# Attention stage: score bound for choosing the per-row maximum path, and the SHORT-window step tables on PE, ACT and DVE

A Trainium2 kernel in raw Bass, reviewed for correctness before it was run.

## The reference

~~~python
import numpy as np
import jax
import jax.numpy as jnp
def _softmax(x, axis=-1):
    return jax.nn.softmax(x, axis=axis)
def _gelu(x):
    return jax.nn.gelu(x, approximate=True)
def _silu(x):
    return jax.nn.silu(x)
def _sigmoid(x):
    return jax.nn.sigmoid(x)
def _layernorm(x, axis=-1, eps=1e-05):
    m = jnp.mean(x, axis=axis, keepdims=True)
    v = jnp.var(x, axis=axis, keepdims=True)
    return (x - m) / jnp.sqrt(v + eps)
def _scatter_add(tgt, idx, src, axis=0):
    return tgt.at[idx].add(src)
def _segment_sum(src, seg, n):
    return jax.ops.segment_sum(src, seg, n)
kernel_name = 'mk_macaron_d1_jaxref_r4_b155b3'
def setup_inputs(seed: int=0):
    np.random.seed(seed)
    _w = jnp.asarray
    def _L0_attn_setup():
        import jax, jax.numpy as jnp
        import numpy as np
        E = 256
        H = 16
        D = E // H
        K = 4
        MAX_SEQ = 2048
        ROPE_BASE = 10000.0
        SCALE = D ** (-0.5)
        def rotate_half(x):
            half = x.shape[-1] // 2
            return jnp.concatenate([-x[..., half:], x[..., :half]], axis=-1)
        def _rope_cache():
            inv_freq = 1.0 / ROPE_BASE ** (jnp.arange(0, D, 2, dtype=jnp.float32) / D)
            t = jnp.arange(MAX_SEQ, dtype=jnp.float32)
            freqs = jnp.outer(t, inv_freq)
            emb = jnp.concatenate([freqs, freqs], axis=-1)
            return (jnp.cos(emb), jnp.sin(emb))
        key = jax.random.key(seed)
        ks = jax.random.split(key, 6)
        B, S = (2, 512)
        w_scale = E ** (-0.5)
        return {'x': jax.random.normal(ks[0], (B, S, E), dtype=jnp.float32), 'Wq': jax.random.normal(ks[1], (E, E), dtype=jnp.float32) * w_scale, 'Wk': jax.random.normal(ks[2], (E, E), dtype=jnp.float32) * w_scale, 'Wv': jax.random.normal(ks[3], (E, E), dtype=jnp.float32) * w_scale, 'Wr': jax.random.normal(ks[4], (E, H * K), dtype=jnp.float32) * w_scale, 'Wo': jax.random.normal(ks[5], (E, E), dtype=jnp.float32) * w_scale}
    _L0_attn_in = _L0_attn_setup()
    def _L0_ffn_setup():
        import math
        import jax, jax.numpy as jnp
        import numpy as np
        D_MODEL = 256
        NUM_EXPERTS = 8
        D_FF_EXPERT = max(64, int(D_MODEL * 4 * 0.25))
        THRESHOLD = 0.9
        CAP_FACTOR = 1.0
        INIT_STD = 0.02
        def _xmoe_route(probs):
            N, E = probs.shape
            order = jnp.argsort(-probs, axis=-1)
            p_sorted = jnp.take_along_axis(probs, order, axis=-1)
            csum = jnp.cumsum(p_sorted, axis=-1)
            reached = (csum >= THRESHOLD).at[:, -1].set(True)
            k_idx = jnp.argmax(reached, axis=-1)
            select_prefix = jnp.arange(E)[None, :] <= k_idx[:, None]
            rows = jnp.arange(N)[:, None]
            assign_mask = jnp.zeros((N, E), dtype=bool).at[rows, order].set(select_prefix)
            rank = jnp.arange(1, E + 1, dtype=probs.dtype)[None, :]
            R_sorted = jnp.where(select_prefix, p_sorted - rank, jnp.full_like(p_sorted, -1000000000.0))
            R = jnp.zeros((N, E), dtype=probs.dtype).at[rows, order].set(R_sorted)
            capacity = int(math.ceil(N / E) * CAP_FACTOR)
            C = min(capacity, N)
            tok_order = jnp.argsort(-R, axis=0)
            topC = tok_order[:C, :]
            keep = jnp.zeros((N, E), dtype=bool).at[topC, jnp.arange(E)[None, :]].set(True)
            final_mask = assign_mask & keep
            return jnp.where(final_mask, probs, jnp.zeros_like(probs))
        key = jax.random.key(seed)
        k_x, k_g, k_w1, k_w2 = jax.random.split(key, 4)
        B, T = (4, 512)
        x = jax.random.normal(k_x, (B, T, D_MODEL), dtype=jnp.float32)
        bound = 1.0 / math.sqrt(D_MODEL)
        gate_w = jax.random.uniform(k_g, (NUM_EXPERTS, D_MODEL), minval=-bound, maxval=bound, dtype=jnp.float32)
        w1 = INIT_STD * jax.random.normal(k_w1, (NUM_EXPERTS, D_FF_EXPERT, D_MODEL), dtype=jnp.float32)
        w2 = INIT_STD * jax.random.normal(k_w2, (NUM_EXPERTS, D_MODEL, D_FF_EXPERT), dtype=jnp.float32)
        return {'x': x, 'gate_w': gate_w, 'w1': w1, 'w2': w2}
    _L0_ffn_in = _L0_ffn_setup()
    _d = {'L0_attn_x': _L0_attn_in['x'], 'L0_attn_Wq': _L0_attn_in['Wq'], 'L0_attn_Wk': _L0_attn_in['Wk'], 'L0_attn_Wv': _L0_attn_in['Wv'], 'L0_attn_Wr': _L0_attn_in['Wr'], 'L0_attn_Wo': _L0_attn_in['Wo'], 'L0_ffn_gate_w': _L0_ffn_in['gate_w'], 'L0_ffn_w1': _L0_ffn_in['w1'], 'L0_ffn_w2': _L0_ffn_in['w2']}
    _x0 = _d['L0_attn_x']
    _d['L0_attn_x'] = jax.random.normal(jax.random.fold_in(jax.random.key(seed), 1), (4, 2048, 256), dtype=_x0.dtype)
    del _x0
    return _d
def reference(L0_attn_x, L0_attn_Wq, L0_attn_Wk, L0_attn_Wv, L0_attn_Wr, L0_attn_Wo, L0_ffn_gate_w, L0_ffn_w1, L0_ffn_w2):
    def _L0_attn_ref(x, Wq, Wk, Wv, Wr, Wo):
        import jax, jax.numpy as jnp
        import numpy as np
        E = 256
        H = 16
        D = E // H
        K = 4
        MAX_SEQ = 2048
        ROPE_BASE = 10000.0
        SCALE = D ** (-0.5)
        def rotate_half(x):
            half = x.shape[-1] // 2
            return jnp.concatenate([-x[..., half:], x[..., :half]], axis=-1)
        def _rope_cache():
            inv_freq = 1.0 / ROPE_BASE ** (jnp.arange(0, D, 2, dtype=jnp.float32) / D)
            t = jnp.arange(MAX_SEQ, dtype=jnp.float32)
            freqs = jnp.outer(t, inv_freq)
            emb = jnp.concatenate([freqs, freqs], axis=-1)
            return (jnp.cos(emb), jnp.sin(emb))
        B, S, _ = x.shape
        q = (x @ Wq).reshape(B, S, H, D).transpose(0, 2, 1, 3)
        k = (x @ Wk).reshape(B, S, H, D).transpose(0, 2, 1, 3)
        v = (x @ Wv).reshape(B, S, H, D).transpose(0, 2, 1, 3)
        logits = (x @ Wr).reshape(B, S, H, K).transpose(0, 2, 1, 3)
        node_probs = jax.nn.softmax(logits, axis=-1)
        expected_pos = jnp.cumsum(node_probs, axis=2) - node_probs
        cos_c, sin_c = _rope_cache()
        pos = jnp.clip(expected_pos, 0.0, MAX_SEQ - 1)
        pf = pos.astype(jnp.int32)
        pc = jnp.minimum(pf + 1, MAX_SEQ - 1)
        frac = (pos - pf.astype(pos.dtype))[..., None]
        cos = cos_c[pf] + frac * (cos_c[pc] - cos_c[pf])
        sin = sin_c[pf] + frac * (sin_c[pc] - sin_c[pf])
        cos_w = jnp.einsum('bhsk,bhskd->bhsd', node_probs, cos)
        sin_w = jnp.einsum('bhsk,bhskd->bhsd', node_probs, sin)
        q_r = q * cos_w + rotate_half(q) * sin_w
        k_r = k * cos_w + rotate_half(k) * sin_w
        node_w = jnp.einsum('bhik,bhjk->bhij', node_probs, node_probs)
        scores = jnp.einsum('bhid,bhjd->bhij', q_r, k_r) * SCALE
        scores = scores + jnp.log(node_w + 1e-08)
        causal = jnp.tril(jnp.ones((S, S), dtype=bool))
        scores = jnp.where(causal[None, None], scores, -jnp.inf)
        attn = jax.nn.softmax(scores, axis=-1)
        out = jnp.einsum('bhij,bhjd->bhid', attn, v)
        out = out.transpose(0, 2, 1, 3).reshape(B, S, E)
        return out @ Wo
    def _L0_ffn_ref(x, gate_w, w1, w2):
        import math
        import jax, jax.numpy as jnp
        import numpy as np
        D_MODEL = 256
        NUM_EXPERTS = 8
        D_FF_EXPERT = max(64, int(D_MODEL * 4 * 0.25))
        THRESHOLD = 0.9
        CAP_FACTOR = 1.0
        INIT_STD = 0.02
        def _xmoe_route(probs):
            N, E = probs.shape
            order = jnp.argsort(-probs, axis=-1)
            p_sorted = jnp.take_along_axis(probs, order, axis=-1)
            csum = jnp.cumsum(p_sorted, axis=-1)
            reached = (csum >= THRESHOLD).at[:, -1].set(True)
            k_idx = jnp.argmax(reached, axis=-1)
            select_prefix = jnp.arange(E)[None, :] <= k_idx[:, None]
            rows = jnp.arange(N)[:, None]
            assign_mask = jnp.zeros((N, E), dtype=bool).at[rows, order].set(select_prefix)
            rank = jnp.arange(1, E + 1, dtype=probs.dtype)[None, :]
            R_sorted = jnp.where(select_prefix, p_sorted - rank, jnp.full_like(p_sorted, -1000000000.0))
            R = jnp.zeros((N, E), dtype=probs.dtype).at[rows, order].set(R_sorted)
            capacity = int(math.ceil(N / E) * CAP_FACTOR)
            C = min(capacity, N)
            tok_order = jnp.argsort(-R, axis=0)
            topC = tok_order[:C, :]
            keep = jnp.zeros((N, E), dtype=bool).at[topC, jnp.arange(E)[None, :]].set(True)
            final_mask = assign_mask & keep
            return jnp.where(final_mask, probs, jnp.zeros_like(probs))
        B, T, D = x.shape
        N = B * T
        xf = x.reshape(N, D)
        probs = jax.nn.softmax(xf @ gate_w.T, axis=-1)
        scores_sel = _xmoe_route(probs)
        h = jax.nn.gelu(jnp.einsum('nd,efd->enf', xf, w1), approximate=False)
        y_e = jnp.einsum('enf,edf->end', h, w2)
        y = jnp.einsum('ne,end->nd', scores_sel, y_e)
        return y.reshape(B, T, D)
    x = L0_attn_x
    x = x + 0.5 * _L0_ffn_ref(_layernorm(x, axis=-1), L0_ffn_gate_w, L0_ffn_w1, L0_ffn_w2)
    x = x + _L0_attn_ref(_layernorm(x, axis=-1), L0_attn_Wq, L0_attn_Wk, L0_attn_Wv, L0_attn_Wr, L0_attn_Wo)
    x = x + 0.5 * _L0_ffn_ref(_layernorm(x, axis=-1), L0_ffn_gate_w, L0_ffn_w1, L0_ffn_w2)
    return x
_drawn_inputs = setup_inputs
def setup_inputs(seed=0):
    import zlib
    import numpy as np
    out = dict(_drawn_inputs(seed))
    spreads = {}
    factors = {'L0_ffn_gate_w': 4.147, 'L0_ffn_w1': 3.983, 'L0_ffn_w2': 3.862}
    for name, (base, spread) in spreads.items():
        noise = np.random.default_rng([zlib.crc32(name.encode()), seed]).standard_normal(out[name].shape)
        drawn = base * np.exp(spread * noise) if base else spread * noise
        out[name] = jnp.asarray(drawn.astype(out[name].dtype))
    for name, factor in factors.items():
        out[name] = (out[name] * factor).astype(out[name].dtype)
    return out
~~~

## The kernel before

This version passed the check below.

Parts that the change does not touch are left out, as marked.

~~~python
import concourse.bass as bass
from concourse import mybir
from contextlib import ExitStack
import numpy as np
F32 = mybir.dt.float32
BF16 = mybir.dt.bfloat16
I32 = mybir.dt.int32
ALU = mybir.AluOpType
ACT = mybir.ActivationFunctionType
AX = mybir.AxisListType
P = 128
D = 256
DK = D // P
LN_EPS = 1e-5
class Chain:
    def __init__(self, eng, sem):
        self.eng, self.sem, self.base, self.n = eng, sem, 0, 0
    def __call__(self, ins):
        self.add(ins)
        self.wait()
    def add(self, ins):
        ins.then_inc(self.sem, 1)
# ... lines 23 to 34 left out
def build_ffn(nc, name, src, dst, residual, gate_w, w1, w2, table):
    N = src.shape[0]
    T = N // P
    NE, F, _ = w1.shape
    FK = F // P
    CAP = -(-N // NE)
    J = CAP // P
    SLOT_LO = 32
    SLOT_HI = CAP // SLOT_LO
    ROW = table.shape[1]
    GT = 4
    G = T // GT
    XB = 6
    SB = 3
    EARLY = 6
    ZW = P - NE
    LANES = P // NE
    KEYS = N // LANES
    TH = 4
    THRESHOLD = 0.9
    NOT_CHOSEN = -8.0
    WHOLE = 2.0 ** 11
    UNIT = 2.0 ** -24
    ROUND = 1.5 * 2.0 ** 23
    ROUNDS = 9
    STEPS = [[3.0 ** (ROUNDS - 1 - n) * unit for n in range(ROUNDS)] for unit in (1.0, UNIT)]
    LOWEST = [NOT_CHOSEN * WHOLE, -0.5 / WHOLE]
    FIRST = 2
    MOVES = 16 * NE
    assert (T, NE, DK, FK, SLOT_HI, KEYS) == (64, 8, 2, 2, 32, 512)
    assert 3 ** ROUNDS > -LOWEST[0] and 3 ** ROUNDS > (1 / WHOLE - LOWEST[1]) / UNIT
    with ExitStack() as ctx:
        def sb(n, shape, dt=F32):
            return ctx.enter_context(nc.sbuf_tensor(f"{name}_{n}", shape, dt))
        def sem(n):
            return ctx.enter_context(nc.semaphore(f"{name}_{n}"))
        pair = [ctx.enter_context(nc.psum_tensor(f"{name}_pair{i}", [P, 2, 512], F32)) for i in range(2)]
        bank = [ctx.enter_context(nc.psum_tensor(f"{name}_bank{i}", [P, 512], F32)) for i in range(4)]
# ... lines 73 to 127 left out
        PK = SLOT_LO * T // 2
# ... lines 129 to 156 left out
        GATE_TURNED, LOGITS_COPIED, EXPED = 1, (2, 4), (3, 5)
        SHIFTED, ORDER_READY, SCORE_READY = (1, 2), 3, 4
        CANDS_READY, COUNTED = SCORE_READY, EXPED[1]
        TURNED = (G // 2 + 4, G + 3)
        TV, GV = T // 2, G // 2
# ... lines 162 to 207 left out
        with nc.Block() as block:
# ... lines 209 to 312 left out
            def _(act):
# ... lines 314 to 316 left out
                def root(g):
                    act.wait_ge(var_ready, g + 1)
                    act.activation(std[g % SB][:, :], var[g % SB][:, :], ACT.Sqrt).then_inc(std_ready, 1)
                def normalise(g):
                    act.wait_ge(rstd_ready, g + 1)
                    for t in range(1, GT):
# ... lines 323 to 337 left out
                for g in range(G):
                    if g + 1 < G:
                        root(g + 1)
                    normalise(g)
                    if g >= 1:
                        turn(g - 1)
# ... lines 344 to 384 left out
            def _(dve):
                ch = Chain(dve, dve_step)
                def statistics(g):
                    q = g % SB
                    dve.wait_ge(x_loaded[g % XB], g // XB * 16 + 16)
# ... lines 390 to 406 left out
                for g in range(2):
                    statistics(g)
                for g in range(G):
                    if g + 2 < G:
                        statistics(g + 2)
                    scale(g)
                def by_t(a):
# ... lines 414 to 469 left out
                def search(h):
                    for n in range(ROUNDS):
# ... lines 472 to 478 left out
                        dve.wait_ge(dve_stage, CANDS_READY + at + 1)
                        with nc.allow_low_precision("whole numbers from -256 to 256 are exact"):
                            dve.tensor_scalar(hit[0][:, :], key_part[h][:, :], cand[:, 0:1], -KEYS / 2.0, ALU.is_ge, ALU.add,
                                              accum_out=count[0][:, :]).then_inc(to_sum, 1)
# ... lines 483 to 689 left out
                            n = 2 * s + f
                            if e >= 1 or n >= 2:
                                pe.wait_ge(h_ready, e * 4 + n - 1)
                            for k in range(DK):
                                last = pe.matmul(bank[n % 2][:, :], w1T[q][:, k, f * P:(f + 1) * P],
                                                 xeT[:, k, s * 512:(s + 1) * 512], start=(k == 0), stop=(k == DK - 1))
                            last.then_inc(h_ps, 1)
                    def output(s):
                        if e == 0 and s == 0:
                            pe.wait_ge(slot_score_ready, 1)
                        for j in range(s * J // 2, (s + 1) * J // 2):
                            pe.wait_ge(h_ready, e * 4 + 2 * s + 2)
                            if e >= 1 or j >= 2:
                                pe.wait_ge(y_ready, e * J + j - 1)
                            for f in range(FK):
                                last = pe.matmul(bank[2 + j % 2][:, 0:D], hT[:, f, j * P:(j + 1) * P],
                                                 w2T[q][:, f, :], start=(f == 0), stop=(f == FK - 1))
                            last.then_inc(y_ps, 1)
                    turn_rows(0)
                    pe.wait_ge(idx_hi_ready, min(e + 2, NE))
                    hidden(0)
                    turn_rows(1)
                    output(0)
                    hidden(1)
                    output(1)
                for q in range(2):
                    slots(q)
                sum_totals(1, FIRST, NE)
                for e in range(NE):
                    expert(e)
                    if e + 2 < NE:
                        slots(e + 2)
def build_attention(nc, x, Wq, Wk, Wv, Wr, Wo, q_parts, k_parts, B):
    N = x.shape[0]
    S = N // B
    TB = S // P
    T = N // P
    H, K = 16, Wr.shape[1] // 16
    HD = D // H
    NF = HD // 2
    HK = H * K
    VW = HD + 1
    EPS = 1e-8
    HALF_SCALE = HD ** -0.25
    LIMIT = 40.0
    MAX_POS = 2048 - 1
    ROPE_BASE = 10000.0
    PARTS = 3
    KQ = 6 * HD
    KS = KQ + 2
    Q_ROWS = [(0, 3, 0), (3, 2, 0), (5, 1, 0)]
    K_ROWS = [(0, 3, 0), (3, 2, 1), (5, 1, 2)]
    CH = 4
    HALF = P // 2
    NC = TB // CH
    HEADS = B * H
    G = 2
    GP = G * P
    PB = TB // G
    TP = T // G
    PHASES = [(0, 1), (2, 3)]
    LEAD = 5
    SHORT, MID, WIDE = 0, 1, 2
    N_SHORT, N_MID = 4, 7
    TAIL = TP - 4
    NK = G * HK
    NH = G * H
    NEG = -1e30
    ROUND = 1.5 * 2.0 ** 23
    PI = float(np.pi)
    TWO_PI_HI = 6.28125
    TWO_PI_LO = 2.0 * PI - TWO_PI_HI
    freq = [float(f) for f in np.float32(1.0) / np.float32(ROPE_BASE) ** (np.arange(0, HD, 2, dtype=np.float32) / HD)]
    NR = sum(1 for f in freq if f * MAX_POS > 3.0)
    assert (TB, H, K, NC, HEADS, NF, NR) == (16, 16, 4, 4, T, 8, 6) and PHASES[-1][-1] == NC - 1
    visits = []
    for b in range(B):
        for phase in PHASES:
            n = NC // (phase[-1] + 1)
            visits += [(tuple(range(b * H + h, b * H + h + n)), phase) for h in range(0, H, n)]
    V = len(visits)
    stints = [(v, e, i) for v, (heads, phase) in enumerate(visits) for e, i in enumerate(heads)]
    units, first_unit, stint_unit, end_of, pieces = [], [], [], {}, []
    for n, (v, e, i) in enumerate(stints):
        phase = visits[v][1]
        if e == 0:
            first_unit.append(len(units))
            pieces.append([(h, t, a, min(1024, (t + 1) * P - a)) for h in range(len(visits[v][0])) for c in phase
                           for t in range(CH * c, CH * c + CH) for a in range(0, (t + 1) * P, 1024)])
# ... lines 779 to 782 left out
    U = len(units)
# ... lines 784 to 808 left out
    NP = max(len(p) for p in pieces)
    NT = max(shape_of(v)[0] * shape_of(v)[2] for v in range(V))
# ... lines 811 to 825 left out
    STORE_AT = (16, 23, 53)
# ... lines 827 to 833 left out
    with ExitStack() as ctx:
        def sb(n, shape, dt=F32):
            return ctx.enter_context(nc.sbuf_tensor(f"at_{n}", shape, dt))
        def sem(n):
            return ctx.enter_context(nc.semaphore(f"at_{n}"))
        ring = [ctx.enter_context(nc.psum_tensor(f"at_ring{i}", [P, 1024], F32)) for i in range(2)]
        mix = [ctx.enter_context(nc.psum_tensor(f"at_mix{i}", [P, 512], F32)) for i in range(2)]
        side = ctx.enter_context(nc.psum_tensor("at_side", [P, 1024], F32))
# ... lines 842 to 852 left out
        freq_t = sb("freq_t", [P, NF, 1])
        cos1 = sb("cos1", [P, NF, 1])
        sin1 = sb("sin1", [P, NF, 1])
        half_pi = sb("half_pi", [P, 1])
        eps_t = sb("eps_t", [P, 1])
        w_all = sb("w_all", [P, DK, 3 * D + HK])
        wo = sb("wo", [P, DK, D])
        vo = sb("vo", [P, T, D])
        prob = sb("prob", [P, T, HK])
        xin = sb("xin", [P, G, D])
        stats = sb("stats", [P, G, 6])
        mv = sb("mv", [P, G, 2])
        var = sb("var", [P, G])
        logv = sb("logv", [P, G])
        rs0 = sb("rs0", [P, G])
        rs1 = sb("rs1", [P, G])
        xn = sb("xn", [P, G, D])
        turned = [sb(f"turned{q}", [P, G * DK, P]) for q in range(2)]
        qk = [sb(f"qk{q}", [P, G, 2 * D]) for q in range(2)]
        logit = sb("logit", [P, NK])
        small = sb("small", [P, NH])
        lexp = sb("lexp", [P, NK])
        acc = sb("acc", [P, HK])
        pos = sb("pos", [P, NK])
        pos_i = sb("pos_i", [P, NK], I32)
        base_t = sb("base_t", [P, NK])
        over_t = sb("over_t", [P, NK])
        g_t = sb("g_t", [P, NK])
        theta = sb("theta", [P, NF * NK])
        angle = sb("angle", [P, NF * NK])
        cs = sb("cs", [P, 2, NF * NK])
        prods = sb("prods", [P, 4, NF * NK])
        sums = sb("sums", [P, 4, NF * NH])
        parts = sb("parts", [P, 4, PARTS, GP], BF16)
        whole = cs[:, 0, 0:NR * NK]
        angle_abs = theta[:, :]
        cs_a, cs_b = (theta[:, n * 2 * NF * NH:(n + 1) * 2 * NF * NH] for n in range(2))
        cosw, sinw = (angle[:, n * NF * NH:(n + 1) * NF * NH] for n in range(2))
        rot_a, rot_b, qkr, squares = (prods[:, n, :] for n in range(4))
        w_in = prods[:, 0, :].rearrange("p (k n) -> p k n", k=DK)
        qT = [sb(f"qT{q}", [KS, S], BF16) for q in range(2)]
        kT = [sb(f"kT{q}", [KS, S], BF16) for q in range(2)]
        val = [sb(f"val{q}", [P, TB, K, VW]) for q in range(2)]
        NE_BUF = 5
        BURST = (range(16, 21), (0, *range(24, 32)), range(64, 73))
        ew = [sb(f"ew{n}", [P, 1024]) for n in range(NE_BUF)]
        mixed = sb("mixed", [P, CH, K, VW])
        summed = sb("summed", [P, CH, VW])
        recip = sb("recip", [P, CH])
        top = sb("top", [P, NP])
        ntop = sb("ntop", [P, NT])
        shift = sb("shift", [NT, 2, P], BF16)
        xres0 = sb("xres", [P, G, D])
        yout0 = sb("yout", [P, G, D])
        xres = [xres0[:, :, :], prods[:, 0, 0:G * D].rearrange("p (g d) -> p g d", g=G)]
        yout = [yout0[:, :, :], prods[:, 1, 0:G * D].rearrange("p (g d) -> p g d", g=G)]
        names = ("consts_ready pool_step dve_step masked w_loaded w_scaled x_loaded var_ready rs_ready xn_ready xnT_ps "
                 "turned_ready vr_ps vr_copied lg_shifted p_exped p_ready pos_ps pos_taken acc_ready "
                 "qk_ps qk_copied angle_ready trig_ready roped qkT_ps hi_ready hi_off mid_ready mid_off "
                 "lo_ready part_stored squared sq_max_ready sq_ps bounded_ready "
                 "s_ps exp_ready av_done u_taken val_ready o_ready max_ps max_taken "
                 "top_ready topT_ps shift_ready shift_loaded max_step "
                 "oT_ps oT_copied post_ps post_summed").split()
        s = {n: sem(n) for n in names}
        res_loaded = [sem(f"res_loaded{q}") for q in range(2)]
        out_stored = [sem(f"out_stored{q}") for q in range(2)]
        qk_loaded = [sem(f"qk_loaded{q}") for q in range(2)]
        x_v = x.rearrange("(t g p) d -> t p g d", g=G, p=P)
        q_pair = q_parts.rearrange("(b h) (f e) a s -> b (h f) e a s", b=B, e=2)
        k_pair = k_parts.rearrange("(b h) (f e) a s -> b (h f) e a s", b=B, e=2)
        def of_head(a, i, turn=0):
            v = a.rearrange("p (b t) (h d) -> p b t h d", b=B, h=H)
            return v[:, (i // H + turn) % B, :, i % H, :]
        def values_of(i):
            return of_head(vo[:, :, :], i, 1)
        def outputs_of(i):
            return of_head(vo[:, :, :], i)
        def values_of_pair(t):
            return of_pair(vo[:, :, :], (t + PB) % TP)
        def of_pair(a, t):
            return a[:, t * G:(t + 1) * G, :]
        def bank(n):
            return side[:, n * 512:(n + 1) * 512]
        PRIME_S, PRIME_U, PRIME_M, PRIME_E = 2, 2, 2, NE_BUF
        def schedule(lead, head_start, first_visit, unit, last_projections):
            for t in range(LEAD):
                lead(t, t - 1 if t else None)
            head_start(LEAD, LEAD - 1)
            first_visit()
# ... lines 942 to 951 left out
        with nc.Block() as block:
# ... lines 953 to 1115 left out
            def _(act):
# ... lines 1117 to 1160 left out
                    def high_part():
                        if fin is not None:
                            act.wait_ge(s["qkT_ps"], fin + 1)
                            act.wait_ge(s["part_stored"], fin * 64)
                            act.activation(parts[:, :, 0, :], side[:, :].rearrange("p (n c) -> p n c", c=GP),
                                           ACT.Copy).then_inc(s["hi_ready"], 1)
                    def middle_part():
                        if fin is not None:
                            act.wait_ge(s["hi_off"], fin + 1)
                            act.activation(parts[:, :, 1, :], side[:, :].rearrange("p (n c) -> p n c", c=GP),
                                           ACT.Copy).then_inc(s["mid_ready"], 1)
                    def low_part():
                        if fin is not None:
                            act.wait_ge(s["mid_off"], fin + 1)
                            act.activation(parts[:, :, 2, :], side[:, :].rearrange("p (n c) -> p n c", c=GP),
                                           ACT.Copy).then_inc(s["lo_ready"], 1)
                    def square():
                        if fin is not None:
                            act.wait_ge(s["roped"], fin + 1)
                            act.activation(squares, qkr, ACT.Square).then_inc(s["squared"], 1)
                    def trig():
                        if new is not None:
                            act.wait_ge(s["angle_ready"], new + 1)
                            act.wait_ge(s["consts_ready"], 2)
                            act.activation(cs[:, 1, :], angle[:, :], ACT.Sin)
                            act.activation(cs[:, 0, :], angle_abs, ACT.Sin, bias=half_pi[:, 0:1], scale=-1.0).then_inc(s["trig_ready"], 1)
                            act.preload_act_table_set("natural_log_exp_and_others")
                    def copy_qk():
                        if new is not None:
                            act.wait_ge(s["qk_ps"], new + 1)
                            if new > 1:
                                act.wait_ge(s["roped"], new - 1)
                            act.activation(qk[new % 2][:, :, :], side[:, :].rearrange("p (g c) -> p g c", g=G), ACT.Copy).then_inc(s["qk_copied"], 1)
                    def next_rsqrt():
                        if new is not None and new + 1 < TP:
                            rsqrt(new + 1)
                    return (copy_turned, copy_v_logits, copy_outputs, softmax_exp, square, high_part, middle_part, low_part, trig,
                            copy_qk, next_rsqrt)
                def lead(new, fin):
                    (copy_turned, copy_v_logits, copy_outputs, softmax_exp, square, high_part, middle_part, low_part, trig,
                     copy_qk, next_rsqrt) = steps(new, fin)
                    for step in (copy_turned, copy_v_logits, copy_qk, softmax_exp, square, high_part, middle_part, low_part,
                                 next_rsqrt, trig):
                        step()
                SHORT_AT = (3, 6, None, 8, 9, 11, 13, 15, 18, 20, 19)
                MID_AT = (4, 6, 10, 9, 15, 17, 19, 22, 26, 28, 23)
                WIDE_AT = (6, 12, 18, 17, 22, 38, 44, 52, 66, 68, 55)
                AHEAD = (0, 1, 3)
                def head_start(new, fin):
                    for n in AHEAD:
                        steps(new, fin)[n]()
                def unit(u, at, kind, new, fin, post):
                    where = (SHORT_AT, MID_AT, WIDE_AT)[kind]
                    if at in where and not (new == LEAD and where.index(at) in AHEAD):
                        steps(new, fin, post)[where.index(at)]()
                    weights(u)
                def last_projections():
                    for post in range(TAIL, TP):
                        q = post % 2
                        act.wait_ge(s["oT_ps"], post + 1)
                        act.activation(turned[q][:, :, :], bank(q).rearrange("p (n c) -> p n c", c=P),
                                       ACT.Copy).then_inc(s["oT_copied"], 1)
                schedule(lead, head_start, lambda: None, unit, last_projections)
            @block.vector
            def _(dve):
                ch = Chain(dve, s["dve_step"])
                held = {}
                dve.sem_inc(s["u_taken"], PRIME_U)
                dve.sem_inc(s["max_taken"], PRIME_M)
                ch(dve.memset(sq_max[:, :], 0.0))
                def statistics(t):
                    dve.wait_ge(s["x_loaded"], t * 16 + 16)
                    for g in range(G):
                        ch.add(dve.bn_stats(stats[:, g, :], xin[:, g, :]))
                    ch.wait()
                    for g in range(G):
                        ch.add(dve.bn_aggr(mv[:, g, :], stats[:, g, :]))
                    ch.wait()
                    dve.tensor_scalar(var[:, :], mv[:, :, 1], LN_EPS, None, ALU.add).then_inc(s["var_ready"], 1)
                def normalise(t):
                    dve.wait_ge(s["rs_ready"], t * 2 + 2)
                    dve.wait_ge(s["var_ready"], t + 1)
                    ch(dve.tensor_tensor(rs1[:, :], rs0[:, :], rs0[:, :], ALU.mult))
                    ch(dve.tensor_tensor(rs1[:, :], rs1[:, :], var[:, :], ALU.mult))
                    ch(dve.tensor_scalar(rs1[:, :], rs1[:, :], -0.5, 1.5, ALU.mult, ALU.add))
                    ch(dve.tensor_tensor(rs1[:, :], rs1[:, :], rs0[:, :], ALU.mult))
                    if t > 0:
                        dve.wait_ge(s["xnT_ps"], t)
                    for g in range(G):
# ... lines 1250 to 1263 left out
                def probabilities(t):
                    return of_pair(prob[:, :, :], t).rearrange("p g n -> p (g n)")
                def positions(t):
                    dve.wait_ge(s["consts_ready"], 2)
                    dve.wait_ge(s["pos_ps"], t + 1)
                    dve.tensor_scalar(pos[:, :], side[:, 0:NK], 0.0, float(MAX_POS), ALU.max, ALU.min).then_inc(s["pos_taken"], 1)
                    dve.wait_ge(s["pos_taken"], t + 1)
                def whole_positions():
# ... lines 1272 to 1275 left out
                    ch.add(dve.tensor_tensor(pos[:, :], pos[:, :], base_t[:, :], ALU.subtract))
                def first_angles(t):
                    def turns(out, a, b):
                        n = b - a
# ... lines 1280 to 1283 left out
                    ch(dve.tensor_tensor(g_t[:, :], pos[:, :], probabilities(t), ALU.mult))
                def count_turns():
                    th = theta[:, 0:NR * NK]
                    ch(dve.tensor_scalar(whole, th, 0.5 / PI, ROUND, ALU.mult, ALU.add))
                    ch(dve.tensor_scalar(whole, whole, -ROUND, None, ALU.add))
                def angles():
                    th, an = theta[:, 0:NR * NK], angle[:, 0:NR * NK]
                    ch(dve.scalar_tensor_tensor(out=an, in0=whole, scalar=-TWO_PI_HI, in1=th, op0=ALU.mult, op1=ALU.add))
                    ch(dve.scalar_tensor_tensor(out=an, in0=whole, scalar=-TWO_PI_LO, in1=an,
                                                op0=ALU.mult, op1=ALU.add))
                def absolute_angles(t):
# ... lines 1295 to 1341 left out
                def bound(t):
                    dve.wait_ge(s["sq_ps"], t + 1)
                    ch(dve.tensor_reduce(sq_top[:, :], side[0:1, 0:P], AX.X, ALU.max))
                    dve.tensor_scalar(bounded[:, t:t + 1], sq_top[:, :], LIMIT / 2, None, ALU.is_le).then_inc(s["bounded_ready"], 1)
                def mix_nodes(u):
                    i, c, n = stints[units[u][0]][2], units[u][1], end_of[u]
# ... lines 1348 to 1381 left out
                    dve.tensor_tensor(yout[q], bank(at).rearrange("p (g d) -> p g d", g=G), xres[q], ALU.add).then_inc(s["post_summed"], 1)
                def find_maxima(v):
                    with dve.If(scores_bounded(dve, v, held) < 1):
                        maxima(v)
                    with dve.Else():
                        dve.sem_inc(s["max_ps"], len(pieces[v]))
                        dve.sem_inc(s["topT_ps"], 1)
                        dve.sem_inc(s["max_taken"], len(pieces[v]))
                        dve.sem_inc(s["max_step"], 2)
                        dve.sem_inc(s["top_ready"], 1)
                        dve.sem_inc(s["shift_ready"], 1)
                statistics(0)
                normalise(0)
                def head_start(new, fin):
                    if fin is not None:
                        turn_weights()
                        rotate(fin, 0)
                    shift_logits(new)
                    if fin is not None:
                        rotate(fin, 1)
                    node_softmax(new)
                    statistics(new + 1)
                    if fin is not None:
                        join_halves()
                    positions(new)
                    whole_positions()
                    first_angles(new)
                    count_turns()
                    angles()
                    absolute_angles(new)
                def lead(new, fin):
                    head_start(new, fin)
                    normalise(new + 1)
                    if fin is not None:
                        largest_squares(fin)
                        bound(fin)
                    for c in (0, 2):
                        node_products(new, c, 2)
                    for c in (0, 2):
                        node_sums(c, 2)
                AHEAD = ("weights", "rotate", "rotate_2", "join", "shift", "softmax", "positions", "whole", "first_angles",
                         "count_turns", "angles", "absolute", "statistics")
                AT = {"weights": (1, 1, 2), "rotate": (2, 2, 4), "rotate_2": (2, 6, 6), "join": (3, 7, 8), "squares": (11, 19, 44),
                      "bound": (17, 23, 58), "residual": (None, 10, 22), "shift": (6, 5, 14), "softmax": (8, 9, 18),
                      "positions": (10, 13, 28), "whole": (10, 13, 29), "first_angles": (11, 14, 31), "count_turns": (12, 15, 33),
                      "angles": (13, 16, 36), "absolute": (14, 17, 38), "statistics": (16, 18, 41), "normalise": (21, 25, 60)}
                PRODUCTS_AT = ({19: 0, 21: 2}, {28: 0, 29: 1, 30: 2, 31: 3}, {70: 0, 74: 1, 78: 2, 82: 3})
                SUMS_AT = ({20: 0, 22: 2}, {29: 0, 30: 1, 31: 2}, {72: 0, 76: 1, 80: 2, 84: 3})
                def unit(u, at, kind, new, fin, post):
                    if u + 2 in first_unit and u + 2 < U:
                        find_maxima(first_unit.index(u + 2))
                    if u - 2 in end_of:
                        mix_nodes(u - 2)
                    more = new is not None and new + 1 < TP
                    step = [name for name in AT if AT[name][kind] == at and not (new == LEAD and name in AHEAD)]
                    per = 2 if kind == SHORT else 1
                    if fin is not None:
                        if "weights" in step:
                            turn_weights()
                        if "rotate" in step:
                            rotate(fin, 0)
                        if "rotate_2" in step:
                            rotate(fin, 1)
                        if "join" in step:
                            join_halves()
                        if "squares" in step:
                            largest_squares(fin)
                        if "bound" in step:
                            bound(fin)
                    if post is not None and "residual" in step:
                        add_residual(post, 0, 1)
                    if new is not None:
                        if "shift" in step:
                            shift_logits(new)
                        if "softmax" in step:
                            node_softmax(new)
                        if "positions" in step:
                            positions(new)
                        if "whole" in step:
                            whole_positions()
                        if "first_angles" in step:
                            first_angles(new)
                        if "count_turns" in step:
                            count_turns()
                        if "angles" in step:
                            angles()
                        if "absolute" in step:
                            absolute_angles(new)
                        if at in SUMS_AT[kind]:
                            node_sums(SUMS_AT[kind][at], per)
                        if at in PRODUCTS_AT[kind]:
                            node_products(new, PRODUCTS_AT[kind][at], per)
                        if kind == MID and at == 31:
                            node_sums(3, per)
                    if more:
                        if "statistics" in step:
                            statistics(new + 1)
                        if "normalise" in step:
                            normalise(new + 1)
                def last_projections():
                    for post in range(TAIL, TP):
# ... lines 1483 to 1490 left out
            def _(pe):
# ... lines 1492 to 1505 left out
                def weighted(u):
# ... lines 1507 to 1522 left out
                    late = u in late_of
                    whole = [(j, t, at + (t - first) * P) for j, first, at in tile_pair(u) for t in range(first + late, CH)]
                    for n, (j, t, col) in enumerate(whole):
                        lastm = add(j, t, col, begin and n == 0, False)
                    if late:
# ... lines 1528 to 1626 left out
                            else:
                                pe.wait_ge(s["qk_copied"], TP)
                            if post is not None:
                                pe.wait_ge(s["post_summed"], post + 1)
                            for n in range(4):
                                for g in range(G):
                                    at = (g * 4 + n) * P
                                    lastm = pe.matmul(side[:, n * GP + g * P:n * GP + (g + 1) * P], qkr[:, at:at + P], ident[:, :],
                                                      is_transpose=True, start=(n % 2 == 0 and g == 0), stop=False, skip_group_check=True)
                            lastm.then_inc(s["qkT_ps"], 1)
                    def take_off(a):
                        for b in range(2):
                            for h in range(0, P, HALF):
                                lastm = pe.matmul(side[h:h + HALF, b * 512:(b + 1) * 512], minus_b[:, h:h + HALF],
                                                  parts[:, 2 * b:2 * b + 2, a, :], start=False, stop=True, skip_group_check=True)
                        return lastm
                    def take_high_off():
                        if fin is not None:
                            pe.wait_ge(s["hi_ready"], fin + 1)
                            take_off(0).then_inc(s["hi_off"], 1)
                    def take_middle_off():
                        if fin is not None:
                            pe.wait_ge(s["mid_ready"], fin + 1)
                            take_off(1).then_inc(s["mid_off"], 1)
                    def turn_squares():
                        if fin is not None:
                            pe.wait_ge(s["lo_ready"], fin + 1)
                            pe.wait_ge(s["sq_max_ready"], fin + 1)
                            pe.transpose(side[0:1, 0:P], sq_max[:, :], ident[:, :]).then_inc(s["sq_ps"], 1)
                    def project_qk():
                        if new is not None:
                            if early:
                                pe.wait_ge(s["vr_copied"], new * 2 + 2)
                            else:
                                pe.wait_ge(s["bounded_ready"], fin + 1)
                            project(0, 2 * D).then_inc(s["qk_ps"], 1)
                    return (turn_inputs, project_values, turn_outputs, output, sums_before, turn_rotated, take_high_off,
                            take_middle_off, turn_squares, project_qk)
                def lead(new, fin):
                    (turn_inputs, project_values, turn_outputs, output, sums_before, turn_rotated, take_high_off,
                     take_middle_off, turn_squares, project_qk) = steps(new, fin, early=True)
                    for step in (turn_inputs, project_values, project_qk, sums_before, turn_rotated, take_high_off,
                                 take_middle_off, turn_squares):
                        step()
                SHORT_AT = (1, 4, None, None, 8, 9, 11, 13, 14, 16)
                MID_AT = (1, 3, 7, 9, 12, 14, 16, 19, 22, 24)
                WIDE_AT = (2, 8, 14, 20, 26, 34, 40, 48, 56, 64)
                AHEAD = (0, 1, 4)
                def head_start(new, fin):
                    for n in AHEAD:
                        steps(new, fin)[n]()
                weighed = [0]
                def weigh_until(u):
                    while weighed[0] <= u:
                        weighted(weighed[0])
                        weighed[0] += 1
                def unit(u, at, kind, new, fin, post):
                    if u + 2 < U:
                        if u + 2 in first_unit:
                            begin_visit(first_unit.index(u + 2))
                        scores(u + 2)
                    weigh_until(u - 1)
                    where = (SHORT_AT, MID_AT, WIDE_AT)[kind]
                    if at in where and not (new == LEAD and where.index(at) in AHEAD):
                        steps(new, fin, post)[where.index(at)]()
                    if at in BURST[kind]:
                        weigh_until(u)
                def project_output(q, at):
                    for g in range(G):
                        for k in range(DK):
                            for h in range(0, P, HALF):
                                lastm = pe.matmul(side[h:h + HALF, at * 512 + g * D:at * 512 + (g + 1) * D], turned[q][:, g * DK + k, h:h + HALF],
                                                  wo[:, k, :], start=(k == 0), stop=(k == DK - 1), skip_group_check=True)
                    return lastm
                def first_visit():
                    pe.wait_ge(s["consts_ready"], 3)
                    begin_visit(0)
                    for u in range(2):
                        scores(u)
                def last_projections():
                    weigh_until(U - 1)
                    def turn_output(post):
                        q = post % 2
                        pe.wait_ge(s["o_ready"], blocks_until(post))
                        pe.wait_ge(s["post_summed"], post - 1 if post > TAIL else post)
                        for g in range(G):
                            for k in range(DK):
                                lastm = pe.transpose(side[:, q * 512 + (g * DK + k) * P:q * 512 + (g * DK + k + 1) * P],
                                                     vo[:, post * G + g, k * P:(k + 1) * P], ident[:, :])
# ... lines 1716 to 1723 left out
def macaron_block(nc, x, Wq, Wk, Wv, Wr, Wo, gate_w, w1, w2, out):
    B, S, _ = x.shape
    x = x.rearrange("b s d -> (b s) d")
    out = out.rearrange("b s d -> (b s) d")
    N = x.shape[0]
    heads, width = 16, Wq.shape[1] // 16
    table = nc.dram_tensor("table", [N, D + w1.shape[0]], F32).ap()
    q_parts = nc.dram_tensor("q_parts", [B * heads, width, 3, S], BF16).ap()
    k_parts = nc.dram_tensor("k_parts", [B * heads, width, 3, S], BF16).ap()
# ... lines 1733 to 1735 left out
_INS = ['L0_attn_x', 'L0_attn_Wq', 'L0_attn_Wk', 'L0_attn_Wv', 'L0_attn_Wr', 'L0_attn_Wo', 'L0_ffn_gate_w', 'L0_ffn_w1', 'L0_ffn_w2']
_OUTS = [((4, 2048, 256), 'float32')]
def kernel(**inputs):
# ... lines 1739 to 1744 left out
    for name in _INS:
        a = _np.ascontiguousarray(inputs[name])
        arrays[f"in_{name}_dram"] = a
        args.append(nc.dram_tensor(f"in_{name}_dram", a.shape, _mybir.dt.from_np(a.dtype), kind="ExternalInput").ap())
    for i, (shape, dtype) in enumerate(_OUTS):
        dt = _mybir.dt.from_np(_np.dtype(dtype))
        args.append(nc.dram_tensor(f"out_{i}_dram", shape, dt, kind="ExternalOutput").ap())
# ... lines 1752 to 1756 left out
~~~

## The change

`LIMIT` falls from 40 to 1, so that with the drawn inputs the attention takes the path that finds row maxima before the exponentials, rather than the path that skips them. The SHORT tables are retimed so that each step sits at or after the steps that feed it, and no step waits across the point where a visit's maxima are found. The PE burst moves by one unit to stay with the projection and the trigonometry. The outputs should still match the reference.

~~~diff
--- before.py
+++ after.py
@@ -730,9 +730,9 @@
     HK = H * K
     VW = HD + 1
     EPS = 1e-8
     HALF_SCALE = HD ** -0.25
-    LIMIT = 40.0
+    LIMIT = 1.0
     MAX_POS = 2048 - 1
     ROPE_BASE = 10000.0
     PARTS = 3
     KQ = 6 * HD
@@ -893,9 +893,9 @@
         qT = [sb(f"qT{q}", [KS, S], BF16) for q in range(2)]
         kT = [sb(f"kT{q}", [KS, S], BF16) for q in range(2)]
         val = [sb(f"val{q}", [P, TB, K, VW]) for q in range(2)]
         NE_BUF = 5
-        BURST = (range(16, 21), (0, *range(24, 32)), range(64, 73))
+        BURST = (range(17, 22), (0, *range(24, 32)), range(64, 73))
         ew = [sb(f"ew{n}", [P, 1024]) for n in range(NE_BUF)]
         mixed = sb("mixed", [P, CH, K, VW])
         summed = sb("summed", [P, CH, VW])
         recip = sb("recip", [P, CH])
@@ -1201,9 +1201,9 @@
                      copy_qk, next_rsqrt) = steps(new, fin)
                     for step in (copy_turned, copy_v_logits, copy_qk, softmax_exp, square, high_part, middle_part, low_part,
                                  next_rsqrt, trig):
                         step()
-                SHORT_AT = (3, 6, None, 8, 9, 11, 13, 15, 18, 20, 19)
+                SHORT_AT = (3, 6, None, 8, 9, 11, 13, 15, 19, 20, 21)
                 MID_AT = (4, 6, 10, 9, 15, 17, 19, 22, 26, 28, 23)
                 WIDE_AT = (6, 12, 18, 17, 22, 38, 44, 52, 66, 68, 55)
                 AHEAD = (0, 1, 3)
                 def head_start(new, fin):
@@ -1422,12 +1422,12 @@
                 AHEAD = ("weights", "rotate", "rotate_2", "join", "shift", "softmax", "positions", "whole", "first_angles",
                          "count_turns", "angles", "absolute", "statistics")
                 AT = {"weights": (1, 1, 2), "rotate": (2, 2, 4), "rotate_2": (2, 6, 6), "join": (3, 7, 8), "squares": (11, 19, 44),
                       "bound": (17, 23, 58), "residual": (None, 10, 22), "shift": (6, 5, 14), "softmax": (8, 9, 18),
-                      "positions": (10, 13, 28), "whole": (10, 13, 29), "first_angles": (11, 14, 31), "count_turns": (12, 15, 33),
-                      "angles": (13, 16, 36), "absolute": (14, 17, 38), "statistics": (16, 18, 41), "normalise": (21, 25, 60)}
-                PRODUCTS_AT = ({19: 0, 21: 2}, {28: 0, 29: 1, 30: 2, 31: 3}, {70: 0, 74: 1, 78: 2, 82: 3})
-                SUMS_AT = ({20: 0, 22: 2}, {29: 0, 30: 1, 31: 2}, {72: 0, 76: 1, 80: 2, 84: 3})
+                      "positions": (9, 13, 28), "whole": (10, 13, 29), "first_angles": (11, 14, 31), "count_turns": (12, 15, 33),
+                      "angles": (13, 16, 36), "absolute": (14, 17, 38), "statistics": (16, 18, 41), "normalise": (22, 25, 60)}
+                PRODUCTS_AT = ({20: 0, 22: 2}, {28: 0, 29: 1, 30: 2, 31: 3}, {70: 0, 74: 1, 78: 2, 82: 3})
+                SUMS_AT = ({21: 0, 23: 2}, {29: 0, 30: 1, 31: 2}, {72: 0, 76: 1, 80: 2, 84: 3})
                 def unit(u, at, kind, new, fin, post):
                     if u + 2 in first_unit and u + 2 < U:
                         find_maxima(first_unit.index(u + 2))
                     if u - 2 in end_of:
@@ -1667,9 +1667,9 @@
                      take_middle_off, turn_squares, project_qk) = steps(new, fin, early=True)
                     for step in (turn_inputs, project_values, project_qk, sums_before, turn_rotated, take_high_off,
                                  take_middle_off, turn_squares):
                         step()
-                SHORT_AT = (1, 4, None, None, 8, 9, 11, 13, 14, 16)
+                SHORT_AT = (1, 4, None, None, 8, 9, 11, 13, 15, 17)
                 MID_AT = (1, 3, 7, 9, 12, 14, 16, 19, 22, 24)
                 WIDE_AT = (2, 8, 14, 20, 26, 34, 40, 48, 56, 64)
                 AHEAD = (0, 1, 4)
                 def head_start(new, fin):
~~~

## The check

The check is the build for the chip, then a run in the instruction-level simulator with its race detector on. The run must end, and the outputs must be finite and agree with the reference within bounds. The ways it can end:

A. it passes
B. a data race: two accesses to the same memory (SBUF, PSUM or DRAM) that nothing orders, a PSUM bank conflict among them
C. a semaphore race: a wait that different increments can meet, or an increment or clear that is not ordered with a wait and can change what the wait sees
D. deadlock or hang: instructions wait on each other for ever, whether the build finds the cycle, the simulator stops, or the run times out
E. NaN or inf turns up in an output or on the way
F. wrong values: finite, but they differ from the reference by more than the check allows
G. a read of memory that was never written or still holds another tile's data, or an access out of bounds
H. the build refuses the kernel: no space, an operand or instruction that the hardware rules do not allow, or a check of the builder such as low-precision accumulation
I. the chip stops the program with an error

## The review, before the run

**What `LIMIT` does.** `bound` tests `sq_top <= LIMIT / 2`. With q and k near unit variance, a 16-wide squared norm after `HALF_SCALE` has a mean of a few units and a maximum near 15. The old threshold of 20 held. The new one, 0.5, fails for every tile, so every visit enters `maxima(v)`. The `Else` branch adds the same totals by hand (`max_ps`, `topT_ps`, `max_taken`, `max_step`, `top_ready`, `shift_ready`), so later waits should see equal counts on either path.

**Deadlock around the maxima (main risk).** DVE calls `find_maxima` at the head of a unit, before that unit's steps. PE calls `begin_visit` at the head of the same unit. The two now wait on each other, so no PE step before that unit may need a DVE step in it or after it. If the pieces use `ring`, which is not shown, ACT must also finish two more units.

A `(0, 1)` visit covers two heads of 2 + 4 units, so 12 units. Four SHORT windows of 24 fill the 96 units of batch 0, and maxima fall at `at` 10 and 22.

- With the old tables, `turn_rotated` (PE 9) needs the logits' positions taken out of `side`, but `positions` ran at DVE 10, behind `find_maxima`. That closes a cycle on this path. `positions` at 9 removes it: DVE softmax 8, PE sums 8, DVE positions 9, PE rotate 9.
- Around 10, ACT 11 `high_part` needs `qkT_ps` from PE 9. Safe.
- Chain to the bound: PE 11, ACT 13, PE 13, ACT 15, PE 15, DVE 17, PE 17. No maxima fall inside it.
- Around 22, `trig` 19 needs DVE 14, `copy_qk` 20 needs PE 17, and `next_rsqrt` 21 needs DVE 16. ACT has no step at 22 or 23.
- `normalise` at 22 runs after `find_maxima` and needs only ACT 21 and an old `xnT_ps`. Its consumer is PE 1 of the next window.

MID visits are 14 units in windows of 32, so maxima reach every even `at`. The unchanged MID pairs still hold: PE 12, DVE 13, PE 14; ACT 22, PE 22, DVE 23, PE 24; ACT 23, DVE 25. WIDE pairs are in order as well.

**Burst, `ew` and `mix`.** Weighting unit 20 starts a chunk and needs the chunk ending at 17 taken, which is `mix_nodes(17)` at DVE 19. Nothing DVE does by then needs PE 20. `weights(23)` needs weighted unit 18, which the burst has already done.

**`side` PSUM.** `project_qk` waits on `bounded_ready`, so the DVE read of `side[0:1, 0:P]` precedes the PE write. `copy_qk` waits on `qk_ps`. The waits that order the accesses are unchanged; only their places moved.

**Products and sums.** Products 20 and 22, sums 21 and 23. `trig` at 19 precedes the first product, which must wait for its results. Index 23 is the last unit of a 24-unit window, and `turn_weights` reads the sums at 1 of the next. `qkr` in `prods` is no longer needed: DVE passed `bound` at 17, after PE's transposes.

**ACT tables.** `trig` ends with `preload_act_table_set("natural_log_exp_and_others")`. `next_rsqrt` and `weights` follow it, and Copy is a filler in every set per the Trainium skill's "ScalarE: Activation LUTs".

**Numerics.** A row shift cancels in the softmax. Scores are bounded near 15, so the exponentials do not vanish in fp32.

**Least trusted.** The body of `maxima`, PE's `begin_visit` and the shift DMA are not shown, and the earlier pass probably did not run them on these inputs. Reuse of `ring`, `top` and `shift` there could hide a race or a cycle through the DMA queue. The visible counts and the even step order argue that the path was designed to run.

A 0.74, B 0.05, C 0.02, D 0.11, E 0.01, F 0.04, G 0.01, H 0.01, I 0.01

Forecast: A

## The result

The version passed the check.

## An earlier try

An earlier version of this change deadlocked:

~~~text
DeadlockException: Deadlock detected!
simulate(): machine quiescent with 36 timeline(s) still parked — deadlock:
  core 0 I-13793: parked on SemWait { wait: SyncWait { sync_type: semaphore, id: 187, ant_name: Some("at_max_ps"), wait_mode: sem_ge_imm, wait_value: Some(49), wait_reg: None }, receive_overhead_ns: 7 }
  core 0 I-13795: parked on DeviceAcquire { device: Engine { engine: DVE, component: WAIT_STAGE }, role: OTHER, parts: DeviceParts { mask: 65535, mode: 0 } }
  core 0 I-13797: parked on DeviceAcquire { device: Engine { engine: DVE, component: WAIT_STAGE }, role: OTHER, parts: DeviceParts { mask: 65535, mode: 0 } }
  core 0 I-13799: parked on DeviceAcquire { device: Engine { engine: DVE, component: WAIT_STAGE }, role: OTHER, parts: DeviceParts { mask: 65535, mode: 0 } }
  core 0 I-13801: parked on DeviceAcquire { device: Engine { engine: DVE, component: WAIT_STAGE }, role: OTHER, parts: DeviceParts { mask: 65535, mode: 0 } }
  core 0 I-13803: parked on DeviceAcquire { device: Engine { engine: DVE, component: WAIT_STAGE }, role: OTHER, parts: DeviceParts { mask: 65535, mode: 0 } }
[cut]
~~~

From that version to this one:

~~~diff
--- before.py
+++ after.py
@@ -1417,19 +1417,19 @@
                         bound(fin)
                     for c in (0, 2):
                         node_products(new, c, 2)
                     for c in (0, 2):
                         node_sums(c, 2)
                 AHEAD = ("weights", "rotate", "rotate_2", "join", "shift", "softmax", "positions", "whole", "first_angles",
                          "count_turns", "angles", "absolute", "statistics")
                 AT = {"weights": (1, 1, 2), "rotate": (2, 2, 4), "rotate_2": (2, 6, 6), "join": (3, 7, 8), "squares": (11, 19, 44),
                       "bound": (17, 23, 58), "residual": (None, 10, 22), "shift": (6, 5, 14), "softmax": (8, 9, 18),
-                      "positions": (10, 13, 28), "whole": (10, 13, 29), "first_angles": (11, 14, 31), "count_turns": (12, 15, 33),
+                      "positions": (9, 13, 28), "whole": (10, 13, 29), "first_angles": (11, 14, 31), "count_turns": (12, 15, 33),
                       "angles": (13, 16, 36), "absolute": (14, 17, 38), "statistics": (16, 18, 41), "normalise": (22, 25, 60)}
                 PRODUCTS_AT = ({20: 0, 22: 2}, {28: 0, 29: 1, 30: 2, 31: 3}, {70: 0, 74: 1, 78: 2, 82: 3})
                 SUMS_AT = ({21: 0, 23: 2}, {29: 0, 30: 1, 31: 2}, {72: 0, 76: 1, 80: 2, 84: 3})
                 def unit(u, at, kind, new, fin, post):
                     if u + 2 in first_unit and u + 2 < U:
                         find_maxima(first_unit.index(u + 2))
                     if u - 2 in end_of:
                         mix_nodes(u - 2)
                     more = new is not None and new + 1 < TP
~~~

## Which parts matter

Each of these was run through the same check:

- the change without its part at lines 734 to 734 (from `LIMIT = 40.0`) of the kernel before: passed the check
- the change without its part at lines 897 to 897 (from `BURST = (range(16, 21), (0, *range(24, 32)), range(64, 73))`) of the kernel before: passed the check
- the change without its part at lines 1205 to 1205 (from `SHORT_AT = (3, 6, None, 8, 9, 11, 13, 15, 18, 20, 19)`) of the kernel before: passed the check

## Why

**The place an earlier try decides.** The riskiest point is the head of the unit that starts two units before a visit.

- DVE code order there: `find_maxima(first_unit.index(u + 2))`, then the steps of that `at`.
- PE code order there: the steps of earlier units, then `begin_visit(first_unit.index(u + 2))`, then this unit's steps.

In the earlier try, `"positions"` stood at SHORT 10, after DVE's `find_maxima` at unit 10. PE's `turn_rotated` stood at 9, before PE's `begin_visit` at unit 10. DVE waited in the maxima for PE's scores. The PE wait is not printed, but `turn_rotated` overwrites the part of `side` that `positions` reads, so it must wait for `pos_taken`. PE therefore waited for a DVE step behind DVE's own wait. The only difference to this version is `"positions": (9, 13, 28)`, and this version passes.

The tool message fits by count. A `(0, 1)` visit has 2 heads × 8 tiles = 16 pieces. Three visits make 48, so a wait for 49 on `at_max_ps` is the first piece of the fourth visit. With 12 units to a visit, that visit starts at unit 36 and its maxima are found at unit 34. That is `at` 10 of the second 24-unit window. The first window escapes because `new == LEAD` skips the `AHEAD` names, and `"positions"` is one of them.

With `positions` at 9, the order is PE sums at 8, DVE `dve.wait_ge(s["pos_ps"], t + 1)` at 9, PE `turn_rotated` at 9. `find_maxima` comes only afterwards.

**Both branches of the bound.** The earlier try also shows that `LIMIT = 1.0` makes DVE enter `maxima` for at least that visit, since the printed `Else` branch only increments. The kernel before had the same 9 and 10 pair and passed with `LIMIT = 40.0`. That fits its skipping the maxima there. The new tables pass with `LIMIT` at 40 as well. The `Else` branch adds `len(pieces[v])` to `max_ps` and to `max_taken`, 1 to `topT_ps`, and so on. A smaller number there could leave later waits short (not run).

**The other SHORT moves.** `normalise` at 22 follows `find_maxima` at 22 and waits on `rs_ready`. ACT's `next_rsqrt` at 21 gives it, and needs DVE's `statistics` at 16, so nothing waits back. Products at 20 follow `trig` at 19, and the last sums at 23 precede `turn_weights` at 1 of the next window. With the old ACT table left in, the check also passes, so its move is not needed to pass it.

**The burst.** With `range(16, 21)` left in, the check passes. The shift by one unit is therefore not what keeps the run alive.

**`side` between the bound and the projection.** DVE reads `side[0:1, 0:P]` in `bound`. Outside `lead`, PE then waits with `pe.wait_ge(s["bounded_ready"], fin + 1)` before `project(0, 2 * D)` writes there. The wait is the same as before; only the units moved.

**Not settled.** The PE table move (14 and 16 to 15 and 17) and the moves of `normalise`, products and sums were not run separately. The printed list of parked instructions is cut before any PE line. The bodies of `maxima` and `begin_visit` are not printed, so their reuse of buffers rests on the race detector's pass.

## On a chip

Nothing shown ran on a chip. By the Trainium skill's PSUM page, the hardware does not arbitrate two engines on one bank and quadrant, so the order among PE, ACT and DVE on `side` rests entirely on the semaphores the simulator checked. The code also picks the branch from the data, so other inputs may mix the two paths in ways this run did not.

## The review in hindsight

The forecast was right, and the deciding step was the unit-10 trace: "`positions` ran at DVE 10, behind `find_maxima`. That closes a cycle on this path. `positions` at 9 removes it". The earlier try shows exactly this deadlock, with that one entry as the only difference. The review got there by setting code order on two engines against the units where maxima fall, 10 and 22 of a 24-unit window.

Its guess that the kernel before "probably did not run" the maxima path is supported: that kernel had the cycle in its tables and still passed.

The doubt over the unprinted `maxima` and `begin_visit` was fair, and it kept D at 0.11. One small slip is "the 96 units of batch 0": 8 visits of 12 units are only the `(0, 1)` phase of that batch. One small gap is that the review did not note that the first window has `positions` done ahead, so that the cycle can first bite in the second window. Neither affected the verdict.

## What to carry to other kernels

When a change makes a rarely taken branch the usual one, re-check every schedule table against the waits inside that branch: a table that passed with the branch skipped may hold a cycle. For each point where engine A waits on engine B, list what stands before B's matching step in code order, and make sure none of it needs, directly or through a third engine, a step of A that comes after the wait. Here one entry, 10 against 9, separated a deadlock from a pass. Where every trip adds the same number, a semaphore value in a deadlock message can be divided by the increments per trip to find the trip.
